# A change to a kernel

A Trainium2 kernel in raw Bass. Each change is traced through the code before it is run; then its result is given, and at the end why.

## The inputs

From the reference program:

~~~python
kernel_name = 'mk_flamingo_gated_d2_seqx_r8_b06e83'
~~~

The reference program's inputs, by name, type and shape:

~~~text
x: float32 [8, 256, 128]
ctx_1024: float32 [8, 512, 128]
g_xattn: float32 [2]
g_ffn: float32 [2]
L0_xattn_Wq: float32 [128, 128]
L0_xattn_bq: float32 [128]
L0_xattn_Wk: float32 [128, 128]
L0_xattn_bk: float32 [128]
L0_xattn_Wv: float32 [128, 128]
L0_xattn_bv: float32 [128]
L0_xattn_Wo: float32 [128, 128]
L0_xattn_bo: float32 [128]
L0_ffn_gate_w: float32 [8, 128]
L0_ffn_gate_b: float32 [8]
L0_ffn_w1: float32 [8, 512, 128]
L0_ffn_b1: float32 [8, 512]
L0_ffn_w2: float32 [8, 128, 512]
L0_ffn_b2: float32 [8, 128]
L1_xattn_sa_wq: float32 [128, 128]
L1_xattn_sa_bq: float32 [128]
L1_xattn_sa_wk: float32 [128, 128]
L1_xattn_sa_bk: float32 [128]
L1_xattn_sa_wv: float32 [128, 128]
L1_xattn_sa_bv: float32 [128]
L1_xattn_ln1_g: float32 [128]
L1_xattn_ln1_b: float32 [128]
L1_xattn_ca_wq: float32 [128, 128]
L1_xattn_ca_bq: float32 [128]
L1_xattn_ca_wk: float32 [128, 128]
L1_xattn_ca_bk: float32 [128]
L1_xattn_ca_wv: float32 [128, 128]
L1_xattn_ca_bv: float32 [128]
L1_xattn_ln2_g: float32 [128]
L1_xattn_ln2_b: float32 [128]
L1_xattn_fc1_w: float32 [128, 512]
L1_xattn_fc1_b: float32 [512]
L1_xattn_fc2_w: float32 [512, 128]
L1_xattn_fc2_b: float32 [128]
L1_xattn_ln3_g: float32 [128]
L1_xattn_ln3_b: float32 [128]
L1_ffn_g1: float32 [128]
L1_ffn_g2: float32 [128]
L1_ffn_wq: float32 [128, 128]
L1_ffn_wk: float32 [128, 32]
L1_ffn_wv: float32 [128, 32]
L1_ffn_wo: float32 [128, 128]
L1_ffn_gate: float32 [128, 4]
L1_ffn_w1: float32 [4, 128, 384]
L1_ffn_w2: float32 [4, 384, 128]
L1_ffn_w3: float32 [4, 128, 384]
~~~

## The kernel

This version passes the check below. Parts that the changes do not touch are left out, as marked.

~~~python
from contextlib import ExitStack
import numpy as np
import concourse.bass as bass
import concourse.mybir as mybir
from concourse.alu_op_type import AluOpType as ALU
F32 = mybir.dt.float32
BF16 = mybir.dt.bfloat16
ACT = mybir.ActivationFunctionType
AX = mybir.AxisListType
P = 128
D = 128
B = 8
SQ = 256
QT = SQ // P
SC = 512
HEADS = 16
HD = D // HEADS
PARTS = 3
ROWS = PARTS * PARTS * HD
MROW = 96
KROWS = MROW + PARTS
GH = 4
NG = HEADS // GH
VW = 32
SCALE = float(HD) ** -0.5
RING = 8
MAX_AT = 1
TWO_ONES = float(np.array(0x3F803F80, np.uint32).view(np.float32))
PARTS_AT, RES_AT, INPUTS_AT = (0, 4), 4, 12
HALVES = 2
HH = HEADS // HALVES
BIG = -1.0e30
E0, H0 = 8, 512
E1, H1 = 4, 384
HF = 512
BLK = 512
NBLK = B * SQ // BLK
BT = BLK // P
EPS = 1e-5
EPS_RMS = 1.1920928955078125e-07
class Lin:
    def __init__(self, k, m=0):
        self.k, self.m = k, m
    def __add__(self, o):
        return Lin(self.k + o.k, self.m + o.m) if isinstance(o, Lin) else Lin(self.k + o, self.m)
    def __sub__(self, o):
        return self + (-o)
    def __mul__(self, c):
        return Lin(self.k * c, self.m * c)
    def half(self):
        return Lin(self.k // 2, self.m // 2)
    def odd(self):
        return self.k % 2
    def on(self, j):
        return self.k if j is None or self.m == 0 else j * self.m + self.k
class Att:
    def __init__(self, n, name, keys, own_kv, rope, wo, tail):
        self.n, self.name, self.keys, self.own_kv, self.rope, self.wo, self.tail = n, name, keys, own_kv, rope, wo, tail
        self.kt = keys // P
        self.slots = HEADS * self.kt * SQ // 1024
        self.hps = HEADS // self.slots
        self.gs = self.slots // NG
        self.lead = 2 * self.gs + 1
ATTS = [
    Att(0, "att0", SC, False, False, True, "gate"),
    Att(1, "att1", SQ, True, False, False, "affine"),
    Att(2, "att2", SC, False, False, False, "affine"),
    Att(3, "att3", SQ, True, True, True, "rms"),
]
SLOT0 = [sum(a.slots for a in ATTS[:n]) * B for n in range(4)]
IN0 = [sum((1 if a.own_kv else 2) for a in ATTS[:n]) * 16 * B // 2 for n in range(4)]
def att_steps(a, misc0, split_post, last_post=()):
    gs, sl = a.gs, a.slots
    segs = []
    count = [misc0]
    def number(steps, iters):
        uses = sum(s[3] for s in steps)
        out = []
        for kind, b, arg, use in steps:
            out.append((kind, b, arg, Lin(count[0], uses if iters else 0) if use else None))
            count[0] += use
        if iters:
            count[0] += uses * (iters - 1)
        segs.append((iters, out))
    def s_units(b, s, out, u):
        out.append(("S", b, (s, u), 0))
        if u == 1 and s % gs == gs - 1:
            out.append(("maxsplit", b, s // gs, 0))
    def project(b):
        return [("q", b, None, 1), ("k", b, None, 1)]
    def output(b):
        it = {6: [("ctx", b, 0, 1)], 7: [("ctx", b, 1, 1)], 15: [("nT", b, None, 1)]}
        if a.wo:
            it[8] = [("aT", b, None, 1)]
            it[11] = [("proj", b, None, 1)]
            it[14] = [("apply", b, None, 0)]
        else:
            it[8] = [("resid", b, None, 0)]
            it[12] = [("apply", b, None, 0)]
        return it
    def body(b, first, left):
        items = {p: [] for p in range(16)}
        def put(p, *steps):
            items[p] += list(steps)
        put(MAX_AT, ("maxT", b, 1, 1))
        if left >= 1:
            for hf in range(HALVES):
                put(PARTS_AT[hf], ("loadqk", b + 1, hf, 0))
        if not first:
            put(RES_AT, ("loadres", b - 1, None, 0))
        put(MAX_AT + 4, ("maxT", b, 2, 1))
        put(MAX_AT + 8, ("maxT", b, 3, 1))
        if left >= 1:
            put(MAX_AT + 12, ("maxT", b + 1, 0, 1))
        if left >= 2:
            put(2, ("q", b + 2, None, 1), ("qsplit", b + 2, None, 0))
            put(4, ("k", b + 2, None, 1), ("ksplit", b + 2, 0, 0))
            put(5, ("qstore", b + 2, None, 0))
            if a.kt > 2:
                put(9, ("ksplit", b + 2, 1, 0))
            put(10 if a.kt == 2 else 14, ("kstore", b + 2, None, 0))
        if not first:
            for p, st in output(b - 1).items():
                put(p, *st)
        if left >= 1:
            put(10, ("v", b + 1, None, 1))
        if left >= 3:
            put(INPUTS_AT, ("loadin", b + 3, None, 0))
        if b.m == 0 and a.n < 2:
            put(7, ("weights", b, None, 0))
        out = []
        for s in range(sl):
            out.append(("E", b, s, 0))
            t = s + a.lead
            lead = (b, t) if t < sl else (b + 1, t - sl)
            has = t < sl or left >= 1
            if has:
                s_units(*lead, out, 0)
            per = 16 // sl
            out += items[per * s]
            if s >= gs or not first:
                out.append(("AV", b if s >= gs else b - 1, ((s // gs - 1) % NG, s % gs), 0))
            if has:
                s_units(*lead, out, 1)
            if per == 2:
                out += items[per * s + 1]
        return out
    pre = [("loadin", Lin(b), None, 0) for b in range(2)]
    for b in range(2):
        pre += project(Lin(b)) + [("qsplit", Lin(b), None, 0), ("ksplit", Lin(b), 0, 0)]
        if a.kt > 2:
            pre.append(("ksplit", Lin(b), 1, 0))
        if last_post:
            old = [("before", st[1], (st[0], st[2]), st[3]) for st in last_post]
            if b == 0:
                at = len(pre) - 5
                pre[at:] = [pre[at], old[0], pre[at + 1], old[1], pre[at + 2], old[2]] + pre[at + 3:]
            else:
                at = len(pre) - 5
                pre[at:at] = old[3:4]
                pre += old[4:]
        if b == 0:
            pre += [("qstore", Lin(b), None, 0), ("kstore", Lin(b), None, 0), ("loadqk", Lin(0), 0, 0), ("loadqk", Lin(0), 1, 0),
                    ("v", Lin(0), None, 1), ("loadin", Lin(2), None, 0)]
    for s in range(a.lead):
        for u in range(2):
            s_units(Lin(0), s, pre, u)
    pre += [("qstore", Lin(1), None, 0), ("kstore", Lin(1), None, 0), ("maxT", Lin(0), 0, 1)]
    number(pre, None)
    number(body(Lin(0), True, 7), None)
    iters = (B - 4) // 2
    number(body(Lin(1, 2), False, 3) + body(Lin(2, 2), False, 3), iters)
    for b in range(2 * iters + 1, B):
        number(body(Lin(b), False, B - 1 - b), None)
    last = Lin(B - 1)
    post = [st for p, sts in sorted(output(last).items()) for st in sts]
    tail = [("loadres", last, None, 0)] + [("AV", last, (NG - 1, p), 0) for p in range(gs)]
    number(tail if split_post else tail + post, None)
    return segs, post, count[0]
def program(nc, dram, outs):
    es = ExitStack()
    with es:
        def sb(name, shape, dt=F32):
            return es.enter_context(nc.sbuf_tensor(name, shape, dt))
        def sem(name):
            return es.enter_context(nc.semaphore(name))
        def scratch(name, shape, dt=F32):
            return nc.dram_tensor(name, shape, dt, kind="Internal").ap()
        T = B * SQ
        feat = {n: scratch(f"feat_{n}", (P, T)) for n in ("att0", "moe0", "att1", "att2", "ffn", "att3", "moe1")}
        rows = {n: scratch(f"rows_{n}", (T, D)) for n in ("x1", "x2", "z", "y1", "y2", "x3", "z4", "u")}
        rows["x"], rows["out"] = dram["x"], outs[0]
        q_scr = scratch("q_parts", (2, PARTS, P, SQ), BF16)
        k_scr = scratch("k_parts", (2, (2 * PARTS - 1) * P * SC), BF16)
        def k_parts(par, keys):
            rows = k_scr[par][0:(2 * PARTS - 1) * P * keys]
            return rows.rearrange("(t p c) -> t p c", t=2 * PARTS - 1, p=P)
        RES = {"att0": ("x", "x1"), "att1": ("z", "y1"), "att2": ("y1", "y2"), "att3": ("z4", "u")}
        NEXT = {"att0": "moe0", "att1": "att2", "att2": "ffn", "att3": "moe1"}
        e_ps = es.enter_context(nc.psum_tensor("e_ps", [P, 2, 1024], F32))
        s_ps = es.enter_context(nc.psum_tensor("s_ps", [P, 2, 512], F32))
        av_ps = es.enter_context(nc.psum_tensor("av_ps", [P, 512], F32))
        misc = es.enter_context(nc.psum_tensor("misc", [P, 512], F32))
        hid_ps = e_ps[:, :, :].rearrange("p a (b c) -> p (a b) c", b=2)
        ident = sb("ident", [P, P])
        identb = sb("identb", [P, P], BF16)
        wts = sb("wts", [P, 16, D])
        WI = {n: i for i, n in enumerate(("att0_q", "att0_k", "att0_v", "att0_o", "att1_q", "att1_k", "att1_v",
                                          "att2_q", "att2_k", "att2_v", "att3_q", "att3_qs", "att3_k", "att3_ks",
                                          "att3_v", "att3_o"))}
        vecs = sb("vecs", [P, 12, D])
        VI = {n: i for i, n in enumerate(("att0_bo", "att0_bv", "att1_bv", "att2_bv", "att1_g", "att1_b",
                                          "att2_g", "att2_b", "ffn_g", "ffn_b", "g1", "att3_g"))}
        cols = sb("cols", [P, 8])
        CI = {n: i for i, n in enumerate(("att0_q", "att0_k", "att1_q", "att1_k", "att2_q", "att2_k", "fc2_b"))}
        qbias = sb("qbias", [P, 8])
        gates = sb("gates", [P, 4])
        tg = sb("tg", [P, 4])
        GI = {"att0": 0, "ffn": 1, "moe0": 2, "moe1": 3}
        ropes = sb("ropes", [P, 4, SQ])
        mask_f = sb("mask_f", [P, 3, P])
        maskb = sb("maskb", [P, 3, P], BF16)
        nhalf = sb("nhalf", [P, BT])
        epss = sb("epss", [P, 2, BT])
        zeros = sb("zeros", [P, QT, GH])
        zero8 = zeros[:, :, :]
        wbig = sb("wbig", [P, 2 * E0 * H0])
        w1_0 = wbig[:, 0:E0 * H0].rearrange("p (e h) -> p e h", e=E0)
        w2_0 = wbig[:, E0 * H0:2 * E0 * H0].rearrange("p (e t d) -> p e t d", e=E0, t=H0 // P)
        w1_1 = wbig[:, 0:E1 * H1].rearrange("p (e h) -> p e h", e=E1)
        w3_1 = wbig[:, E1 * H1:2 * E1 * H1].rearrange("p (e h) -> p e h", e=E1)
        w2_1 = wbig[:, 2 * E1 * H1:3 * E1 * H1].rearrange("p (e t d) -> p e t d", e=E1, t=H1 // P)
        fc1 = wbig[:, 3 * E1 * H1:3 * E1 * H1 + HF]
        fc2 = wbig[:, 3 * E1 * H1 + HF:3 * E1 * H1 + 2 * HF].rearrange("p (t d) -> p t d", t=HF // P)
        b1_0 = sb("b1_0", [P, E0, H0 // P])
        b2_0 = sb("b2_0", [E0, D])
        gw0 = sb("gw0", [P, E0])
        gb0 = sb("gb0", [P, E0])
        iota = sb("iota", [P, E0])
        sel_f = sb("sel_f", [E0, E0, P])
        sel_b = sb("sel_b", [E0, E0, P], BF16)
        fc1b = sb("fc1b", [P, HF // P])
        gw1 = sb("gw1", [P, E1])
        Kst = sb("Kst", [P, 2, HEADS, SC], BF16)
        Kst2 = Kst[:, :, :, :].rearrange("p a h c -> p a (h c)")
        def k_heads(keys):
            return Kst2[:, :, 0:HEADS * keys].rearrange("p a (h c) -> p a h c", h=HEADS)
        Qst = sb("Qst", [P, 2, HEADS, SQ], BF16)
        Vx = sb("Vx", [P, 2, SC // P, HEADS, VW])
        prob = sb("prob", [P, RING, 1024])
        OT = sb("OT", [P, 2, NG, SQ])
        inT = sb("inT", [P, 2, SQ])
        ctxT = sb("ctxT", [P, 2, SC])
        qk = sb("qk", [P, 3 * SC])
        kf, rk = qk[:, 0:SC], qk[:, SC:2 * SC]
        qf, rq = qk[:, 2 * SC:2 * SC + SQ], qk[:, 2 * SC + SQ:3 * SC]
        qp = sb("qp", [P, PARTS, SQ], BF16)
        kp = sb("kp", [P, PARTS, SC], BF16)
        rt = sb("rt", [P, 2, SQ])
        nmax = sb("nmax", [P, 4, QT, GH])
        mres = sb("mres", [P, 2, QT * GH])
        mparts = sb("mparts", [P, 4, QT, PARTS, GH], BF16)
        mrow = sb("mrow", [PARTS * GH, 2, SQ], BF16)
        rden = sb("rden", [P, HEADS])
        att = sb("att", [P, QT, D])
        aT = sb("aT", [P, SQ])
        res = sb("res", [P, 2, QT, D])
        newres = sb("newres", [P, 2, QT, D])
        normed = sb("normed", [P, 2, QT, D])
        nT = sb("nT", [P, SQ])
        stats = sb("stats", [P, BT, 6])
        mv = sb("mv", [P, BT, 2])
        rin = sb("rin", [P, BT])
        rstd = sb("rstd", [P, BT])
        hid = prob[:, 0:4, :].rearrange("p a (b c) -> p (a b) c", b=2)
        gated = prob[:, 4:8, :].rearrange("p a (b c) -> p (a b) c", b=2)
        fin = sb("fin", [P, 2, BLK])
        fres = OT[:, 0, :, :].rearrange("p a b -> p (a b)").rearrange("p (a t d) -> p a t d", a=2, t=BT)
        fres2 = OT[:, 1, :, :].rearrange("p a b -> p (a b)").rearrange("p (a t d) -> p a t d", a=2, t=BT)
        ft1, ft2, ft3 = (qk[:, SC * n:SC * n + SC].rearrange("p (t d) -> p t d", t=BT) for n in range(3))
        ysb, fT = ctxT[:, 0, :], ctxT[:, 1, :]
        lg = sb("lg", [P, BT, E0])
        lg2 = sb("lg2", [P, BT, E0])
        lg3 = sb("lg3", [P, BT, E0])
        lg4 = sb("lg4", [P, BT, E0])
        oh1 = sb("oh1", [P, BT, E0])
        mx = sb("mx", [P, BT])
        mn = sb("mn", [P, BT])
        ohb = sb("ohb", [P, BT, E0], BF16)
        ohT = sb("ohT", [E0, BLK], BF16)
        ohTf = sb("ohTf", [E0, BLK])
        tmp = sb("tmp", [P, 512])
        const_loaded = sem("const_loaded")
        weights_loaded = sem("weights_loaded")
        operands_set = sem("operands_set")
        consts_made = sem("consts_made")
        in_loaded = [sem("in_loaded0"), sem("in_loaded1")]
        q_stored = [sem("q_stored0"), sem("q_stored1")]
        k_stored = [sem("k_stored0"), sem("k_stored1")]
        qk_loaded = [[sem(f"qk_loaded{par}_{hf}") for hf in range(HALVES)] for par in range(2)]
        rows_landed = [sem("rows_landed0"), sem("rows_landed1")]
        res_loaded = [sem("res_loaded0"), sem("res_loaded1")]
        out_stored = [sem("out_stored0"), sem("out_stored1")]
        s_filled = sem("s_filled")
        s_drained = sem("s_drained")
        e_filled = sem("e_filled")
        probs_ready = sem("probs_ready")
        av_filled = sem("av_filled")
        av_drained = sem("av_drained")
        misc_filled = sem("misc_filled")
        misc_drained = sem("misc_drained")
        q_ready = sem("q_ready")
        k_ready = sem("k_ready")
        q_split = sem("q_split")
        k_split = sem("k_split")
        max_split = sem("max_split")
        stats_ready = sem("stats_ready")
        rstd_ready = sem("rstd_ready")
        norm_ready = sem("norm_ready")
        fin_loaded = [sem("fin_loaded0"), sem("fin_loaded1")]
        f_loaded = [sem("f_loaded0"), sem("f_loaded1")]
        f_stats = sem("f_stats")
        f_rstd = sem("f_rstd")
        f_norm = sem("f_norm")
        gate_ready = sem("gate_ready")
        exp_in = sem("exp_in")
        exp_out = sem("exp_out")
        mask_filled = sem("mask_filled")
        hid_filled = sem("hid_filled")
        hid_ready = sem("hid_ready")
        gated_ready = sem("gated_ready")
        gated_used = sem("gated_used")
        y_filled = sem("y_filled")
        y_ready = sem("y_ready")
        plan = []
        misc_at = 0
        stored_at = 0
        fstat_at = fnorm_at = fload_at = fin_at = 0
        hid_at = mask_at = ga_at = gate_at = yb_at = 0
        order = ["norm0", "att0", "moe0", "att1", "att2", "ffn", "att3", "moe1"]
        atts = {a.name: a for a in ATTS}
        for name in order:
            ph = {"name": name, "misc": misc_at, "stored": stored_at}
            if name in atts:
                ph["att"] = atts[name]
                ph["segs"], post, misc_at = att_steps(atts[name], misc_at, True, post if name == "att2" else ())
                stored_at += 2 * 16 * B // 2
            else:
                if name != "norm0":
                    ph["before"], ph["post"] = plan[-1]["att"], post
                ph.update(fstat=fstat_at, fnorm=fnorm_at, fload=fload_at, fin=fin_at, hid=hid_at, mask=mask_at,
                          ga=ga_at, gate=gate_at, y=yb_at)
                misc_at += len(FF_ORDER[name])
                stored_at += 16 * NBLK // 2 * {"norm0": 1, "moe0": 3, "ffn": 3, "moe1": 1}[name]
                fload_at += 8 * NBLK // 2 * {"norm0": 1, "moe0": 2, "ffn": 4, "moe1": 4}[name]
                fin_at += 16 * NBLK // 2 // (1 + (name == "norm0"))
                fstat_at += NBLK * {"norm0": 1, "moe0": 1, "ffn": 3, "moe1": 0}[name]
                fnorm_at += NBLK * {"norm0": 1, "moe0": 1, "ffn": 1, "moe1": 0}[name]
                hid_at += NBLK * {"norm0": 0, "moe0": E0 * 4, "ffn": 4, "moe1": E1 * 3}[name]
                ga_at += NBLK * {"norm0": 0, "moe0": E0 * 4, "ffn": 0, "moe1": E1 * 3}[name]
                mask_at += NBLK * {"norm0": 0, "moe0": E0, "ffn": 0, "moe1": E1}[name]
                gate_at += NBLK * {"norm0": 0, "moe0": 1, "ffn": 0, "moe1": 1}[name]
                yb_at += NBLK * (name != "norm0")
            plan.append(ph)
        FF = {
# ... lines 366 to 372 left out
        CONSTS = 16 * 6
        WEIGHTS = 16 * 10
# ... lines 375 to 377 left out
        FIRST_BLOCK = {a.n: plan[i - 1]["stored"] + 16 * FF[plan[i - 1]["name"]]["stores"] for a in ATTS
                       for i, p in enumerate(plan) if p["name"] == a.name and plan[i - 1]["name"] in FF}
        V_USE = {}
# ... lines 381 to 386 left out
        def v_made(a, b):
            if (a.name, b.k, b.m) in V_USE:
                return V_USE[(a.name, b.k, b.m)] + 1
            base = V_USE[(a.name, 2, 2)]
            return Lin(base.k + (b.k - 2) * (base.m // 2) + 1, base.m if b.m else 0)
        def post_misc(ph, k):
            key = (("post", k), 0)
            return Lin(ph["misc"] + FF_ORDER[ph["name"]].index(key)) if key in FF_ORDER[ph["name"]] else None
        def post_step(step_fn, ph, k):
            kind, b, arg, use = ph["post"][k]
            step_fn(ph["before"], kind, b, arg, post_misc(ph, k), None)
        def tail_misc(ph, i):
            return FF_ORDER[ph["name"]].index(("nT", i))
        block = es.enter_context(nc.Block())
        def batch_no(a, b):
            return b + B * a.n
        def group_no(a, b, g):
            return (b + B * a.n) * NG + g
        def slot_no(a, b, s):
            return b * a.slots + (SLOT0[a.n] + s)
        def in_count(a, b):
            per = 16 if a.own_kv else 32
            return b.half() * per + (IN0[a.n] + per)
        def value(eng, c, j):
            return c.on(j) if j is None or c.m == 0 else eng.snap(c.on(j))
        def run_att(eng, ph, step_fn):
            for iters, steps in ph["segs"]:
                if iters:
                    with eng.Fori(0, iters) as j:
                        for st in steps:
                            step_fn(ph["att"], st[0], st[1], st[2], st[3], j)
                else:
                    for kind, b, arg, use in steps:
                        if kind == "before":
                            step_fn(ATTS[ph["att"].n - 1], arg[0], b, arg[1], use, None)
                        else:
                            step_fn(ph["att"], kind, b, arg, use, None)
        @block.sync
        def _(sp):
            n_const = [0]
            def const(dst, src):
                sp.dma_start(dst, src).then_inc(const_loaded, 16)
                n_const[0] += 1
            def weight(dst, src):
                sp.dma_start(dst, src).then_inc(weights_loaded, 16)
            count_regs = [sp.alloc_register(f"count{i}") for i in range(2)]
            def early(c, j, i):
                if j is None or c.m == 0:
                    return c.k
                sp.reg_mov(count_regs[i], c.on(j))
                return count_regs[i]
            def load_fin(name, i):
                sp.dma_start(fin[:, i % 2, :], feat[name][:, i * BLK:(i + 1) * BLK]).then_inc(fin_loaded[i % 2], 16)
            def load_block(ph, i):
                name, f = ph["name"], FF[ph["name"]]
                par = i % 2
                if i >= 2 and name != "norm0":
                    sp.wait_ge(out_stored[par], ph["stored"] + 16 * f["stores"] * (i // 2))
                blk = slice(i * BLK, (i + 1) * BLK)
                for dst, src in {"norm0": [(fres if i < 2 else fres2, "x")], "moe0": [(fres, "x1")], "ffn": [(fres, "y2"), (fres2, "x2")],
                                 "moe1": [(fres, "u"), (fres2, "x3")]}[name]:
                    landed = fin_loaded if name == "norm0" and i >= 2 else f_loaded
                    sp.dma_start(dst[:, par, :, :], rows[src][blk, :].rearrange("(t p) d -> p t d", p=P)) \
                        .then_inc(landed[par], 16)
# ... lines 451 to 476 left out
            def store_rows(name, blk, par):
                for src, dst in {"norm0": [], "moe0": [(ft1, "x2"), (ft2, "z")], "ffn": [(ft2, "x3"), (ft3, "z4")],
                                 "moe1": [(ft1, "out")]}[name]:
                    sp.dma_start(rows[dst][blk, :].rearrange("(t p) d -> p t d", p=P), src[:, :, :]) \
                        .then_inc(out_stored[par], 16)
            def att_step(a, kind, b, arg, m, j):
# ... lines 483 to 496 left out
                elif kind == "loadin":
# ... lines 498 to 514 left out
                    if not a.own_kv:
                        sp.dma_start(ctxT[:, par, :], dram["ctxT"][at]).then_inc(in_loaded[par], 16)
                elif kind == "qstore":
                    before = early(n.half() * 96, j, 0)
                    sp.wait_ge(q_split, (n + 1).on(j))
                    if n.m or n.k >= 2:
                        for hf in range(HALVES):
                            sp.wait_ge(qk_loaded[par][hf], before)
                    sp.dma_start(q_scr[par].rearrange("t p c -> p t c"), qp[:, :, :]).then_inc(q_stored[par], 16)
                elif kind == "kstore":
                    sp.wait_ge(k_split, (n + 1).on(j))
                    dst = k_parts(par, a.keys).rearrange("t p c -> p t c")
                    sp.dma_start(dst[:, 0:3, :], kp[:, :, 0:a.keys]).then_inc(k_stored[par], 16)
                    sp.dma_start(dst[:, 3:5, :], kp[:, 0:2, 0:a.keys]).then_inc(k_stored[par], 16)
                elif kind == "loadqk":
                    stored_q = early((n.half() + 1) * 16, j, 0)
                    stored_k = early((n.half() + 1) * 32, j, 1)
                    done = (arg + 1) * a.slots // HALVES
                    if a.name == "att2" and b.m == 0 and b.k < 2:
                        sp.wait_ge(e_filled, SLOT0[a.n])
# ... lines 535 to 610 left out
            def ones_rows():
                po.drain()
                po.memset(Kst[MROW:P, :, :, :].bitcast(F32), TWO_ONES).then_inc(operands_set, 1)
            def split(src, parts, r, c0, c1, sem_in, count, j):
                po.drain()
                po.wait_ge(sem_in, count)
                po.tensor_tensor(r[:, c0:c1], src[:, c0:c1], parts[:, 0, c0:c1], ALU.subtract)
                po.drain()
                po.tensor_copy(parts[:, 1, c0:c1], r[:, c0:c1])
                po.drain()
                return po.tensor_tensor(parts[:, 2, c0:c1], r[:, c0:c1], parts[:, 1, c0:c1], ALU.subtract)
# ... lines 622 to 650 left out
            def rsqrt(t, how):
                if how == 2:
                    po.tensor_tensor(rin[:, 0:t], mv[:, 0:t, 0], mv[:, 0:t, 0], ALU.mult)
                    po.drain()
                    po.tensor_tensor(rin[:, 0:t], rin[:, 0:t], mv[:, 0:t, 1], ALU.add)
                    po.drain()
                    po.tensor_tensor(rin[:, 0:t], rin[:, 0:t], epss[:, 1, 0:t], ALU.add)
                else:
                    po.tensor_tensor(rin[:, 0:t], mv[:, 0:t, 1], epss[:, 0, 0:t], ALU.add)
                po.drain()
                return po.tensor_tensor(rstd[:, 0:t], rin[:, 0:t], nhalf[:, 0:t], ALU.pow)
# ... lines 662 to 790 left out
            def stats_of(src, t):
                ve.drain()
                for i in range(t):
                    ve.bn_stats(stats[:, i, :], src[:, i, :])
                ve.drain()
                for i in range(t):
                    last = ve.bn_aggr(mv[:, i, :], stats[:, i, :])
                return last
            def apply_norm(dst, src, t, rms=False):
                for i in range(t):
                    if rms:
                        last = ve.tensor_scalar(dst[:, i, :], src[:, i, :], rstd[:, i:i + 1], None, ALU.mult)
                    else:
                        last = ve.tensor_scalar(dst[:, i, :], src[:, i, :], mv[:, i, 0:1], rstd[:, i:i + 1],
                                                ALU.subtract, ALU.mult)
                return last
            def over(v, t):
                return vecs[:, VI[v], :].unsqueeze(1).to_broadcast([P, t, D])
# ... lines 809 to 1059 left out
        def _(pe):
            pe.wait_ge(consts_made, 1)
            def take_misc(m, j):
                if m.m or m.k > 0:
                    pe.wait_ge(misc_drained, m.on(j))
            def att_step(a, kind, b, arg, m, j):
# ... lines 1066 to 1070 left out
                if kind == "S":
                    s, u = arg
                    c = slot_no(a, b, s) * 2 + u
                    if u == 0 and s % (a.slots // HALVES) == 0:
                        pe.wait_ge(qk_loaded[par][s // (a.slots // HALVES)], ((n.half() + 1) * 96).on(j))
                    Ks = k_heads(a.keys)
                    if c.m or c.k >= 2:
# ... lines 1078 to 1178 left out
            def ff_block(ph):
                name, f = ph["name"], FF[ph["name"]]
                ybase = {"moe0": 0, "ffn": 1, "moe1": 2}.get(name, 0)
                for kind, i in FF_STEPS[name]:
# ... lines 1183 to 1186 left out
                    if (kind, i) in FF_ORDER[name]:
                        take_misc(Lin(ph["misc"] + FF_ORDER[name].index((kind, i))), None)
                    x = fin[:, par, :]
                    if kind == "nT":
# ... lines 1191 to 1286 left out
    def tail(i):
        if name == "moe1":
            return [("back", i)]
        if name == "moe0":
            return [("back", i), ("tail2", i), ("nT", i)]
        return [("back", i), ("tail2", i), ("tail3", i), ("tail4", i), ("nT", i)]
    def gate(i):
        return [("gate", i), ("choose", i), ("spread", i)] if name != "ffn" else []
# ... lines 1295 to 1325 left out
POST_AT = {"moe0": (2, 5), "ffn": (4, 6), "moe1": (2, 5)}
FF_STEPS = {"norm0": ff_steps("norm0", 0, 0, 0), "moe0": ff_steps("moe0", E0, 4, 4), "ffn": ff_steps("ffn", 1, 4, 4),
            "moe1": ff_steps("moe1", E1, 3, 3)}
POST_USES = {"moe0": (0, 1, 2, 3, 5), "ffn": (0, 1, 4), "moe1": (0, 1, 2, 3, 5)}
FF_ORDER = {n: [s for s in st if s[0] in ("nT", "gate", "spread", "back")
                or (s[0][0] == "post" and s[0][1] in POST_USES[n])] for n, st in FF_STEPS.items()}
def kernel(**inputs):
# ... lines 1333 to 1385 left out
    dram = {n: nc.dram_tensor(f"in_{n}", v.shape, mybir.dt.from_np(v.dtype), kind="ExternalInput").ap()
            for n, v in host.items()}
    out = nc.dram_tensor("out", (B * SQ, D), F32, kind="ExternalOutput").ap()
# ... lines 1389 to 1392 left out
~~~

## The check

Each version is built for the chip and then run in the instruction-level simulator with its race detector on. The run must end, and the outputs must be finite and agree with the reference within bounds. A version can fail by a data race, a semaphore race, a deadlock, NaN or inf, wrong values, a read of memory that it has not written, or a refusal by the build. The simulator fills memory that was never written with NaN and refuses most reads of bytes that still belong to an earlier tile.

## Change 1, to the kernel above

~~~diff
--- before.py
+++ after.py
@@ -26,8 +26,8 @@
 RING = 8
 MAX_AT = 1
 TWO_ONES = float(np.array(0x3F803F80, np.uint32).view(np.float32))
-PARTS_AT, RES_AT, INPUTS_AT = (0, 4), 4, 12
-HALVES = 2
+PARTS_AT, RES_AT, INPUTS_AT = (0, 3, 7, 11), 4, 12
+HALVES = 4
 HH = HEADS // HALVES
 BIG = -1.0e30
 E0, H0 = 8, 512
~~~

### Trace

1. Hunk inventory, one hunk.
   - `PARTS_AT` goes from `(0, 4)` to `(0, 3, 7, 11)`: the positions in `body` at which `loadqk` steps of block b+1 are placed.
   - `HALVES` goes from 2 to 4, so `HH = HEADS // HALVES` goes from 8 to 4. This touches the `qk_loaded` semaphores (two parities times HALVES), the `loadqk` steps, the wait in `qstore`, `done`, the wait in the tensor engine's "S" step, and the `Qst`/`Kst` slices loaded.

2. Are there enough semaphores? `qk_loaded = [[sem(...) for hf in range(HALVES)] for par in range(2)]` grows from 4 to 8. The printed list of the others is about fifty names. The Trainium skill's big-picture page gives 256 per NeuronCore, so this fits. No SBUF buffer is sized by HALVES or HH in the printed allocations.

3. Does `body` index `PARTS_AT` properly? `for hf in range(HALVES): put(PARTS_AT[hf], ("loadqk", b + 1, hf, 0))` reads entries 0 to 3 of a four-entry tuple, and `items` has keys 0 to 15. Positions 0, 3, 7 and 11 exist. With 8 slots `per` is 2, so odd positions come out through `items[per * s + 1]`, and with 16 slots through `items[per * s]`. All four quarters of blocks 1 to 7 are therefore issued.

4. Who issues block 0? `body` only loads b+1, so the first block comes from `pre`. The printed text is `("loadqk", Lin(0), 0, 0), ("loadqk", Lin(0), 1, 0)`, two literal steps that do not follow HALVES. With HALVES at 2 these were all the pieces. With HALVES at 4 they are pieces 0 and 1 out of 0 to 3. No printed step is a `loadqk` of block 0 with argument 2 or 3.

5. Which slots need pieces 2 and 3? Take att0: keys 512, so `kt` = 4, `slots` = 16 * 4 * 256 / 1024 = 16, `gs` = 4, `lead` = 9. The tensor engine's "S" step has
   `if u == 0 and s % (a.slots // HALVES) == 0: pe.wait_ge(qk_loaded[par][s // (a.slots // HALVES)], ((n.half() + 1) * 96).on(j))`.
   The divisor is now 16 // 4 = 4, so waits occur at s = 0, 4, 8 and 12, on pieces 0, 1, 2 and 3. In `pre`, `for s in range(a.lead)` issues s = 0 to 8 for block 0. With n = 0 the target is 96.
   - s = 0: piece 0, issued in `pre`.
   - s = 4: piece 1, issued in `pre`.
   - s = 8: `qk_loaded[0][2]` must reach 96, and nothing in `pre` issues that piece.
   Under the old value the divisor was 8, so s = 8 asked for piece 1, which was loaded.

6. Could one printed `loadqk` step cover more than its own piece? The remainder of that branch is left out. Its visible `done = (arg + 1) * a.slots // HALVES` treats `arg` as one piece: 4 slots for argument 0, 8 for argument 1. The body issues one step for every `hf`. If a single step incremented several pieces, the per-piece targets, 96 for each block of a parity, would be overshot. The visible use thus matches one piece per step.

7. Could a later step release the wait? Another increment of `qk_loaded[0][2]` must come from an even block: block 2, whose `loadqk` lies in `body(Lin(1, 2), ...)`. The sync queue has to pass `body(Lin(0), True, 7)` first. There, position 5 holds `("qstore", b + 2)`, with `sp.wait_ge(q_split, (n + 1).on(j))`, which is 3 for block 2. That split follows the "q" projection of block 2, at position 2 of the same body. The tensor engine runs its steps in the order of `segs`, so it reaches that projection only after `pre`, including S at s = 8. Tensor waits for sync's block-2 load, and sync waits for a split that depends on tensor's block-2 projection.

8. Does anything earlier fail? The four-way pieces 0 and 1 for block 0 sit after `qstore` and `kstore` of block 0 in the same order as before. `norm0` does not use HALVES in the printed lines. att1 would have 8 slots and a divisor of 2, also integral, but it is not reached. Unloaded heads 8 to 15 are not read as stale bytes, since the wait stands before the S matmuls at s = 8.

9. Weighing: semaphore space and `PARTS_AT` indexing hold. The fault is the hardcoded two-step prologue against four pieces. It is met in att0's prologue on every schedule, before any wrong or unwritten operand for those heads is read. The forecast is a deadlock, with the tensor engine stuck on `qk_loaded[0][2] >= 96` and sync stuck at block 2's `qstore`.

Verdict before the run: it deadlocks (chance of passing: 2 in 100).

### Result

The version deadlocked.

~~~text
DeadlockException: Deadlock detected!
simulate(): machine quiescent with 23 timeline(s) still parked — deadlock:
  core 0 I-11032: parked on SemWait { wait: SyncWait { sync_type: semaphore, id: 112, ant_name: Some("qk_loaded0_2"), wait_mode: sem_ge_imm, wait_value: Some(96), wait_reg: None }, receive_overhead_ns: 12 }
  core 0 I-120: parked on SemWait { wait: SyncWait { sync_type: semaphore, id: 131, ant_name: Some("misc_drained"), wait_mode: sem_ge_imm, wait_value: Some(10), wait_reg: None }, receive_overhead_ns: 0 }
  core 0 I-2122: parked on SemWait { wait: SyncWait { sync_type: semaphore, id: 132, ant_name: Some("q_ready"), wait_mode: sem_ge_imm, wait_value: Some(3), wait_reg: None }, receive_overhead_ns: 35 }
  core 0 I-3893: parked on SemWait { wait: SyncWait { sync_type: semaphore, id: 130, ant_name: Some("misc_filled"), wait_mode: sem_ge_imm, wait_value: Some(10), wait_reg: None }, receive_overhead_ns: 8 }
  core 0 I-6754: parked on SemWait { wait: SyncWait { sync_type: semaphore, id: 124, ant_name: Some("s_filled"), wait_mode: sem_ge_imm, wait_value: Some(17), wait_reg: None }, receive_overhead_ns: 7 }
[cut]
~~~

## Trying a fix

Steps 4 and 5 found this fault: `qk_loaded0_2`, awaited at 96 by the tensor engine's S step at s = 8, gets no increment because the prologue lists only pieces 0 and 1. The block-0 list must follow `HALVES`, which also supplies piece 3 and covers all four attentions.

~~~diff
--- before.py
+++ after.py
@@ -161,5 +161,7 @@
                 pre += old[4:]
         if b == 0:
-            pre += [("qstore", Lin(b), None, 0), ("kstore", Lin(b), None, 0), ("loadqk", Lin(0), 0, 0), ("loadqk", Lin(0), 1, 0),
+            pre += [("qstore", Lin(b), None, 0), ("kstore", Lin(b), None, 0)]
+            pre += [("loadqk", Lin(0), hf, 0) for hf in range(HALVES)]
+            pre += [
                     ("v", Lin(0), None, 1), ("loadin", Lin(2), None, 0)]
     for s in range(a.lead):
~~~

Block 0 of every attention now issues four pieces, so each piece semaphore reaches 96 per block of its parity, which both the S steps and `qstore` expect. The body places each piece before its first S slot: with 16 slots those are s = 7, 11, 15 and 3 of the next body; with 8 slots also in time. The remaining risk is a two-piece assumption in the left-out part of the `loadqk` branch, or a race it hides; the visible `done` scales with `HALVES`, which speaks against it. Chance of passing: 87 in 100.

The patched version passed the check.

The run confirms the repair, though not on a chip: the patch cures the fault and adds no order beyond the piece loads that the waits need. It gives up nothing of the change: all four pieces and `PARTS_AT` stay. The forecast's 96 for each piece and block rests on a left-out part of the `loadqk` branch; the passing run fits it. No other printed list of block 0's pieces needs mending.

## Why change 1 failed

The rule comes from the code: a wait needs an increment that can come about while the wait still stands. Here the body loads only later blocks, and the next increment of `qk_loaded[0][2]` after the prologue, block 2's, cannot be reached while the tensor engine is parked, so only the prologue's own list could supply it. Before the change the two literal steps happened to equal `HALVES`, so every piece that a wait could name was loaded. A chip would hang too (not run): the Trainium skill's hang page lists unsatisfiable semaphore waits as a cause.

The trace in hindsight. Step 5 decided it, with step 4's observation that the two literal steps do not follow `HALVES`. Step 6 inferred one piece per step although the rest of the `loadqk` branch is left out; both runs support it, since two steps left piece 2 short and four steps let the patched version pass. Step 7's circle holds, because sync cannot reach block 2's load without passing block 2's `qstore`. That sync stopped at this `qstore`, as steps 7 and 9 have it, is not shown: no `q_split` wait stands in the printed part of the message, and the `misc_drained` wait may be sync's, at an earlier step.

To carry over. When a constant that counts pieces of a load changes, check every place that lists the pieces by hand, above all the prologue for the first block, against each wait indexed by that constant.
